# A change to a kernel

A Trainium2 kernel in Tile for eight cores. Each change is traced through the code before it is run; then its result is given, and at the end why.

## The inputs

From the reference program:

~~~python
kernel_name = 'mk_seq_preln_d1_jaxref_r4_8b9ab8'
~~~

The reference program's inputs, by name, type and shape, before any split over the cores:

~~~text
L0_attn_x: bfloat16 [2, 1024, 512]
L0_attn_Wq: bfloat16 [512, 64]
L0_attn_Wk: bfloat16 [512, 64]
L0_attn_Wv: bfloat16 [512, 128]
L0_attn_Wo: bfloat16 [128, 512]
L0_attn_Wb: bfloat16 [512, 64]
L0_attn_bb: bfloat16 [64]
L0_attn_Wd: bfloat16 [512, 64]
L0_attn_bd: bfloat16 [64]
L0_ffn_w1: bfloat16 [1408, 512]
L0_ffn_w2: bfloat16 [1408, 512]
L0_ffn_w3: bfloat16 [512, 1408]
~~~

## The kernel

This version passes the check below.

~~~python
import numpy as np
import ml_dtypes
from concourse import mybir
import concourse.bass as bass
from concourse.libnrt import PhysicalAddress, get_dma_mask_from_physical, logical_to_physical_core_id
A = mybir.AluOpType
F = mybir.ActivationFunctionType
ET = mybir.EngineType
BF = mybir.dt.bfloat16
F32 = mybir.dt.float32
F16 = mybir.dt.float16
I16 = mybir.dt.int16
U16 = mybir.dt.uint16
ALL8 = ("core_a", "core_b", "hbm")
EPS_LN = 1e-5
EPS_Q = 1e-8
NW = 1408 * 512
LEV = [64, 32, 16, 8, 4]
NLEV = len(LEV)
NCOL = 9
def input_shard_spec():
    return {
        "L0_attn_x": ("core_a", ("core_b", "hbm"), None),
        "L0_ffn_w1": (ALL8, None),
        "L0_ffn_w2": (ALL8, None),
        "L0_ffn_w3": (ALL8, None),
    }
def _tables():
    C = 128
    r = np.arange(C)[:, None]
    t = np.arange(C)[None, :]
    M = np.zeros((C, NCOL + 1, C), np.float32)
    M[:, 0] = -1.0 * (r <= t)
    for i, b in enumerate(LEV):
        mid = t // (2 * b) * 2 * b + b
        M[:, 1 + i] = -1.0 * np.where(t < mid, (r > t) & (r < mid), (r >= mid) & (r <= t))
    for j in range(3):
        M[:, 6 + j] = -1.0 * ((r <= t) & (r > 4 * (t // 4) + j))
    M[:, 9] = -1.0 * (r > t)
    mask = np.zeros((C, 3, C), np.float32)
    s = np.arange(C)[:, None]
    mask[:, 0] = (s // 4 == t // 4) & (s <= t)
    for i, b in ((1, 4), (2, 8)):
        mask[:, i] = (s // (2 * b) == t // (2 * b)) & (s % (2 * b) < b) & (t % (2 * b) >= b)
    return M.reshape(C, -1), mask.reshape(C, -1)
def kernel(tc, ins, outs):
    nc = tc.nc
    out = outs[0]
    G8 = [list(range(8))]
    x = ins["L0_attn_x"]
    M_np, mask_np = _tables()
    mt_d = nc.inline_tensor(M_np.astype(np.float16), name="mt")
    mk_d = nc.inline_tensor(mask_np.astype(np.float16), name="mk")
    id_d = nc.inline_tensor(np.eye(128, dtype=np.float32).astype(ml_dtypes.bfloat16), name="ident")
    cm_np = np.zeros((8, 128, 5), np.float32)
    for c in range(8):
        m = [1.0 if j < c % 4 else 0.0 for j in range(3)]
        cm_np[c, :] = [1 - m[1], 1 - m[2], m[0], m[1], m[2]]
    cm_d = nc.inline_tensor(cm_np, name="coremask")
    v, s, pe, gp, sy = nc.vector, nc.scalar, nc.tensor, nc.gpsimd, nc.sync
    with tc.sbuf_pool(name="sb", bufs=1) as sb, tc.psum_pool(name="ps", bufs=1) as ps:
        def T(shape, dt, name):
            return sb.tile(shape, dt, name=name)
        def P(tag, shape=None, dt=F32, name=None):
            return ps.tile(shape or [128, 512], dt, name=name or tag, tag=tag)
        MP = [(0, 4), (4, 8), (8, 11)]
        KP = [(0, 6), (6, 11)]
        gall = T([128, 8, 4], F32, "gall")
        sall = T([128, 8, 130], BF, "sall")
        w12all = [T([128, 8, (b - a) * 128], BF, f"w12all{i}") for i, (a, b) in enumerate(MP)]
        w3all = [T([128, 8, (b - a) * 64], BF, f"w3all{i}") for i, (a, b) in enumerate(KP)]
        land = [T([128, 8, 512], BF, "land0"), T([128, 8, 256], BF, "land1"), T([128, 8, 256], BF, "land2")]
        shared = [gall, sall] + w12all + w3all + land
        with tc.collective(replica_groups=G8, shared_outs=[t[:] for t in shared], sems=13) as cc, \
                tc.manual_schedule(engines={ET.PE, ET.Activation, ET.DVE, ET.SP}):
            sem = iter(cc.sems)
            def bcast(dst, src):
                h = next(sem)
                inc = cc.remote_dma_broadcast_einops(dst[:], src, remote_sem=h, repeat="R p f -> S p R f")
                cc.wait_inc(h, inc, acquire=[dst[:]])
            s.preload_act_table_set("natural_log_exp_and_others")
            x_sb = T([128, 2, 512], BF, "x_sb")
            W3 = T([128, 3, 4, 64], BF, "W3")
            Wv = T([128, 4, 128], BF, "Wv")
            Wq = T([128, 4, 64], BF, "Wq")
            stage = T([128, 4, 64], BF, "stage_wb")
            v4 = lambda nm: ins[nm][:, :].rearrange("(p a) k -> p a k", a=4)
            w12 = [T([88, 2, 512], BF, f"w{i}s") for i in (1, 2)]
            w3s = T([64, 1408], BF, "w3s")
            Mt = T([128, 1280], F16, "Mt")
            mk = T([128, 384], F16, "mk")
            wo = T([128, 512], BF, "wo")
            cm = T([128, 5], F32, "cm")
            ident = T([128, 128], BF, "ident_sb")
            brow = T([128, 128], BF, "brow")
            bst = T([1, 64], BF, "bst")
            bdc = T([128, 1], BF, "bdc")
            top = T([128, 128], BF, "top")
            sy.dma_start(out=x_sb[:, 0, :], in_=x[0, 0:128, :])
            sy.dma_start(out=stage[:], in_=v4("L0_attn_Wb"))
            sy.dma_start(out=x_sb[:, 1, :], in_=x[0, 128:256, :])
            sy.dma_start(out=W3[:, 1], in_=v4("L0_attn_Wd"))
            sy.dma_start(out=W3[:, 2], in_=v4("L0_attn_Wk"))
            for i, nm in enumerate(("L0_ffn_w1", "L0_ffn_w2")):
                sy.dma_start(out=w12[i][:], in_=ins[nm][:, :].rearrange("(j p) d -> p j d", j=2))
            sy.dma_start(out=Wv[:], in_=v4("L0_attn_Wv"))
            sy.dma_start(out=w3s[:], in_=ins["L0_ffn_w3"][:, :])
            sy.dma_start(out=Mt[:], in_=mt_d[:, :])
            sy.dma_start(out=Wq[:], in_=v4("L0_attn_Wq"))
            sy.dma_start(out=wo[:], in_=ins["L0_attn_Wo"][:, :])
            pid_sp = sy.partition_id()
            sy.dma_start(out=cm[:], in_=cm_d[bass.ds(pid_sp, 1), :, :].rearrange("o p f -> (o p) f"))
            gp.dma_start(out=ident[:], in_=id_d[:, :])
            gp.dma_start(out=bst[:], in_=ins["L0_attn_bb"][:].rearrange("(o k) -> o k", o=1))
            gp.memset(brow[:], 0.0)
            gp.dma_start(out=brow[0:1, 64:128], in_=ins["L0_attn_bd"][:].rearrange("(o k) -> o k", o=1))
            gp.memset(top[:], 0.0)
            gp.memset(top[0:1, :], 1.0)
            ones = T([128, 128], BF, "ones")
            gp.memset(ones[:], 1.0)
            onesf = T([128, 128], F32, "onesf")
            gp.memset(onesf[:], 1.0)
            neg = T([128, 128], F16, "neg")
            gp.memset(neg[:], -1.0)
            gp.tensor_scalar(out=brow[0:1, 0:64], in0=bst[:], scalar1=-1.0, scalar2=None, op0=A.mult)
            gp.dma_start(out=mk[:], in_=mk_d[:, :])
            for c in range(2):
                gp.dma_start(out=bdc[c * 64:(c + 1) * 64, :], in_=ins["L0_attn_bd"][:].rearrange("(k o) -> k o", o=1))
            bdf = T([128, 1], F32, "bdf")
            gp.tensor_copy(bdf[:], bdc[:])
            kz = T([128, 516], BF, "kz")
            gp.memset(kz[:], 0.0)
            tl = T([128, 2], F32, "tl")
            gp.memset(tl[:], 1.0)
            dmy = T([128, 128], BF, "dmy")
            v.memset(dmy[:], 0.0)
            epst = T([128, 1], F32, "epst")
            v.memset(epst[:], EPS_LN)
            gpart = T([128, 4], F32, "gpart")
            v.memset(gpart[:], 0.0)
            s_send = T([128, 130], BF, "s_send")
            v.memset(s_send[:, 128:130], 0.0)
            pid_v = v.partition_id()
            base_v = (pid_v // 4) * 4
            s.activation(W3[:, 0], stage[:], F.Copy, scale=-1.0)
            def fill(dst, n):
                for _ in range(n):
                    pe.matmul(dst[:, 0:128], lhsT=dmy[:], rhs=dmy[:], start=True, stop=True)
            fill(P("b4", name="DM"), 37)
            def stats(src, tag):
                st = T([128, 6], F32, "st" + tag)
                v.bn_stats(st[:], src)
                mv = T([128, 2], F32, "mv" + tag)
                return lambda: (v.bn_aggr(mv[:], st[:]), mv)[1]
            def rstd(mv, tag):
                lv = T([128, 1], F32, "lv" + tag)
                s.activation(lv[:], mv[:, 1:2], F.Ln, bias=epst[:])
                rs = T([128, 1], F32, "rs" + tag)
                s.activation(rs[:], lv[:], F.Exp, scale=-0.5)
                return rs
            xT = T([128, 4, 256], BF, "xT")
            hx = T([128, 2, 512], BF, "hx")
            tpx = [P("b3", [128, 4, 128], BF, "tpx0"), P("b7", [128, 4, 128], BF, "tpx1")]
            TM = [P(f"b{c}", name=f"TM{c}") for c in range(2)]
            KM = P("b4", name="KM")
            V = P("b2", name="V")
            def xpose(c):
                for a in range(4):
                    pe.transpose(tpx[c][:, a, :], hx[:, c, :].rearrange("p (d a) -> p a d", a=4)[:, a, :], ident[:])
            def proj(c):
                cs = slice(c * 128, (c + 1) * 128)
                for a in range(4):
                    pe.matmul(TM[c][:, 0:192], lhsT=xT[:, a, cs], rhs=W3[:, :, a, :], start=(a == 0), stop=False)
                pe.matmul(TM[c][:, 0:128], lhsT=top[:], rhs=brow[:], start=False, stop=True)
            def projv(c):
                cs = slice(c * 128, (c + 1) * 128)
                for a in range(4):
                    pe.matmul(V[:, c * 128:(c + 1) * 128], lhsT=xT[:, a, cs], rhs=Wv[:, a, :], start=(a == 0), stop=(a == 3))
            def projk(c, g, w):
                cs = slice(c * 128, (c + 1) * 128)
                o = KM[c * 64:(c + 1) * 64, g * 128:(g + 1) * 128]
                for a in range(4):
                    pe.matmul(o, lhsT=w[:, a, :], rhs=xT[:, a, cs], start=(a == 0), stop=(a == 3))
            def apply(dst, src, mv, rs):
                v.tensor_scalar(out=dst, in0=src, scalar1=mv[:, 0:1], scalar2=rs[:], op0=A.subtract, op1=A.mult)
            ab = T([88, 2, 1024], BF, "ab")
            ab3 = T([64, 1408], BF, "ab3")
            def absw(dst, src):
                v.tensor_scalar(out=dst.bitcast(U16), in0=src.bitcast(U16), scalar1=0x7FFF, scalar2=None, op0=A.bitwise_and)
            raw12 = T([128, 1408], BF, "raw12")
            raw3 = T([128, 11, 64], BF, "raw3")
            tpw = {}
            def wpose(i):
                if i < 2:
                    tp = tpw[i] = P(f"b{5 + i}", [128, 4, 176], BF, f"tpw{i}")
                    for k in range(4):
                        for j in range(2):
                            pe.transpose(tp[:, k, j * 88:(j + 1) * 88], w12[i][:, j, k * 128:(k + 1) * 128], ident[0:88, 0:88])
                else:
                    tp = tpw[2] = P("b4", [128, 11, 64], BF, "tpw3")
                    for m in range(11):
                        pe.transpose(tp[:, m, :], w3s[:, m:1408:11], ident[0:64, 0:64])
            def wevac(i, p, f):
                a, b = MP[p]
                o = raw12[:, a * 128:b * 128].rearrange("p (q m w k) -> p w k q m", q=16, w=2, k=4)[:, i]
                f(o, tpw[i][:].rearrange("p k (q m) -> p k q m", m=11)[:, :, :, a:b])
            e = T([128, 2, 128], F32, "e")
            u = T([128, 2, 128], F32, "u")
            l = T([128, 2, 128], F32, "l")
            L = T([128, 2, 64], F16, "L")
            Lf = L[:].rearrange("p c k -> p (c k)")
            dtm = T([128, 2, 64], F32, "dtm")
            dk = T([128, 2, 64], F32, "dk")
            vsb = T([128, 2, 128], BF, "vsb")
            ek = T([128, 128], F32, "ek")
            uk = T([128, 128], F32, "uk")
            lk = T([128, 128], F32, "lk")
            def sp_u(dst, src):
                v.tensor_scalar(out=dst, in0=src, scalar1=1e18, scalar2=1.0, op0=A.min, op1=A.add)
            def sp_L(c):
                v.scalar_tensor_tensor(out=L[:, c], in0=TM[c][:, 0:64], scalar=6.0e4, in1=l[:, c, 0:64], op0=A.min, op1=A.max)
            def sp_d(c):
                v.tensor_tensor(out=dtm[:, c], in0=TM[c][:, 64:128], in1=l[:, c, 64:128], op=A.max)
            f0 = stats(x_sb[:, 0], "a0")
            mv0 = f0()
            f1 = stats(x_sb[:, 1], "a1")
            rs0 = rstd(mv0, "a0")
            mv1 = f1()
            rs1 = rstd(mv1, "a1")
            apply(hx[:, 0], x_sb[:, 0], mv0, rs0)
            xpose(0)
            wpose(0)
            apply(hx[:, 1], x_sb[:, 1], mv1, rs1)
            xpose(1)
            absw(ab[:, 0], w12[0][:].rearrange("p j d -> p (j d)"))
            s.copy(xT[:, :, 0:128], tpx[0][:])
            absw(ab[:, 1], w12[1][:].rearrange("p j d -> p (j d)"))
            wpose(1)
            v.tensor_copy(xT[:, :, 128:256], tpx[1][:])
            proj(0)
            proj(1)
            for p in range(3):
                wevac(0, p, s.copy)
            absw(ab3[:], w3s[:])
            s.activation(e[:, 0], TM[0][:, 0:128], F.Exp)
            wevac(1, 0, s.copy)
            projv(0)
            projv(1)
            sp_u(u[:, 0], e[:, 0])
            s.activation(l[:, 0], u[:, 0], F.Ln)
            for c in range(2):
                projk(c, 2, W3[:, 1])
            s.activation(e[:, 1], TM[1][:, 0:128], F.Exp)
            sp_L(0)
            GP = P("b3", name="GP")
            for i in range(2):
                for k in range(8):
                    pe.matmul(GP[:, i:i + 1], lhsT=ab[:, i, k * 128:(k + 1) * 128], rhs=ones[0:88, 0:1], start=(k == 0), stop=(k == 7))
            for k in range(11):
                pe.matmul(GP[:, 2:3], lhsT=ab3[:, k * 128:(k + 1) * 128], rhs=ones[0:64, 0:1], start=(k == 0), stop=(k == 10))
            sp_u(u[:, 1], e[:, 1])
            s.activation(l[:, 1], u[:, 1], F.Ln)
            s.copy(vsb[:], V[:, 0:256].rearrange("p (c d) -> p c d", c=2))
            sp_d(0)
            sp_L(1)
            s.activation(ek[:], KM[:, 256:384], F.Exp, bias=bdf[:])
            v.tensor_tensor(out=dk[:, 0], in0=TM[0][:, 128:192], in1=dtm[:, 0], op=A.mult)
            sp_u(uk[:], ek[:])
            v.tensor_copy(gpart[:, 0:3], GP[:, 0:3])
            bcast(gall, gpart[:])
            sp_d(1)
            s.activation(lk[:], uk[:], F.Ln)
            sfx = Mt[:, 1152:1280]
            SU = P("b7", name="SU")
            pe.matmul(SU[:, 64:128], lhsT=sfx, rhs=L[:, 1, :], start=True, stop=True)
            pe.matmul(SU[:, 128:192], lhsT=sfx, rhs=L[:, 0, :], start=True, stop=True)
            pe.matmul(SU[:, 0:64], lhsT=sfx, rhs=L[:, 0, :], start=True, stop=False)
            pe.matmul(SU[:, 0:64], lhsT=neg[:], rhs=L[:, 1, :], start=False, stop=True)
            for h in range(2):
                hs = slice(h * 64, h * 64 + 64)
                pe.matmul(SU[hs, 192:193], lhsT=L[:, 0, :], rhs=neg[:, 0:1], start=True, stop=False)
                pe.matmul(SU[hs, 192:193], lhsT=L[:, 1, :], rhs=neg[:, 0:1], start=False, stop=True)
            pe.matmul(SU[64:128, 193:194], lhsT=L[:, 0, :], rhs=neg[:, 0:1], start=True, stop=True)
            v.tensor_tensor(out=dk[:, 1], in0=TM[1][:, 128:192], in1=dtm[:, 1], op=A.mult)
            DA = P("b5", name="DA")
            pe.matmul(DA[:], lhsT=Lf, rhs=Mt[:, 512:1024], start=True, stop=True)
            es = T([128, 192], F32, "es")
            s.activation(es[:], SU[:, 0:192], F.Exp)
            s.activation(s_send[:, 128:129], SU[:, 192:193], F.Exp)
            s.activation(tl[64:128, 0:1], SU[64:128, 193:194], F.Exp)
            for c in range(2):
                projk(c, 1, W3[:, 2])
            ks = T([128, 192], BF, "ks")
            v.tensor_tensor(out=ks[:, 0:128], in0=es[:, 0:128], in1=dk[:].rearrange("p c k -> p (c k)"), op=A.mult)
            v.tensor_tensor(out=ks[:, 128:192], in0=es[:, 128:192], in1=dk[:, 0], op=A.mult)
            dkm = T([128, 128], F32, "dkm")
            dkb = T([128, 128], BF, "dkb")
            v.scalar_tensor_tensor(out=dkm[:], in0=KM[:, 256:384], scalar=bdf[:], in1=lk[:], op0=A.add, op1=A.max)
            E = T([128, NCOL, 128], BF, "E")
            Ef = E[:].rearrange("p n t -> p (n t)")
            s.activation(Ef[:, 512:1024], DA[:], F.Exp)
            ST = P("b3", name="ST")
            for h in range(2):
                hs = slice(h * 64, h * 64 + 64)
                for c in range(2):
                    pe.matmul(ST[hs, 0:128], lhsT=ks[:, c * 64:(c + 1) * 64], rhs=vsb[:, c, :], start=(c == 0), stop=(c == 1))
            pe.matmul(ST[64:128, 128:256], lhsT=ks[:, 128:192], rhs=vsb[:, 0, :], start=True, stop=True)
            for c in range(2):
                projk(c, 0, Wq)
            D2 = P("b2", name="D2")
            pe.matmul(D2[:, 0:128], lhsT=Lf, rhs=Mt[:, 1024:1152], start=True, stop=True)
            GA = P("b7", name="GA")[:, 0:32]
            pe.matmul(GA, lhsT=onesf[:], rhs=gall[:].rearrange("p r f -> p (r f)"), start=True, stop=True)
            DB = P("b0", name="DB")
            pe.matmul(DB[:], lhsT=Lf, rhs=Mt[:, 0:512], start=True, stop=True)
            v.tensor_tensor(out=dkb[:], in0=KM[:, 128:256], in1=dkm[:], op=A.mult)
            v.tensor_copy(s_send[:, 0:128], ST[:, 0:128])
            bcast(sall, s_send[:])
            wevac(1, 1, s.copy)
            wevac(1, 2, s.copy)
            v.tensor_copy(kz[:].rearrange("p (j s) -> p j s", s=129)[:, :, 0:128:4], dkb[:].rearrange("p (t j) -> p j t", j=4))
            qb = T([128, 128], BF, "qb")
            s.copy(qb[:], KM[:, 0:128])
            s.activation(Ef[:, 1024:1152], D2[:, 0:128], F.Exp)
            s.activation(Ef[:, 0:512], DB[:], F.Exp)
            S0 = T([128, 128], BF, "S0")
            s.copy(S0[64:128], ST[64:128, 128:256])
            gam = T([128, 4], F32, "gam")
            inv = T([128, 4], F32, "inv")
            v.tensor_reduce(out=gam[:], in_=GA.rearrange("p (r f) -> p f r", r=8), axis=mybir.AxisListType.X, op=A.add)
            cp = T([128, 3], F32, "cp")
            v.tensor_scalar(out=cp[:], in0=cm[:, 2:5], scalar1=tl[:, 0:1], scalar2=None, op0=A.mult)
            v.tensor_scalar(out=inv[:], in0=gam[:], scalar1=1.0 / NW, scalar2=EPS_Q, op0=A.mult, op1=A.add)
            v.reciprocal(inv[:], inv[:])
            SC, OT, Y = {}, {}, {}
            for c in range(2):
                SC[c] = P("b1" if c else "b5", name=f"SC{c}")
            Q = T([128, NCOL, 128], BF, "Q")
            K = T([128, NLEV, 128], BF, "K")
            def qmul(a, b):
                v.tensor_tensor(out=Q[:, a:b], in0=E[:, a:b], in1=qb[:].unsqueeze(1).to_broadcast([128, b - a, 128]), op=A.mult)
            def kmul(a, b):
                v.tensor_tensor(out=K[:, a:b], in0=E[:, 1 + a:1 + b], in1=dkb[:].unsqueeze(1).to_broadcast([128, b - a, 128]), op=A.mult)
            qmul(4, 9)
            kmul(3, 5)
            q12 = T([128, 176, 2, 4], I16, "q12")
            q3 = T([128, 704], I16, "q3")
            s12 = T([128, 1408], BF, "s12")
            s3 = T([128, 704], BF, "s3")
            r12 = raw12[:].rearrange("p (i w k) -> p i w k", w=2, k=4)
            q12f = q12[:].rearrange("p i w k -> p (i w k)")
            def quant(p0, p1):
                a, b = MP[p0][0] * 16, MP[p1 - 1][1] * 16
                for w in range(2):
                    v.tensor_scalar(out=q12[:, a:b, w, :], in0=r12[:, a:b, w, :], scalar1=inv[:, w:w + 1], scalar2=1.0, op0=A.mult, op1=A.min)
                v.tensor_scalar(out=s12[:, 8 * a:8 * b], in0=q12f[:, 8 * a:8 * b], scalar1=-1.0, scalar2=None, op0=A.max)
                for i in range(p0, p1):
                    bcast(w12all[i], s12[:, MP[i][0] * 128:MP[i][1] * 128])
            qmul(0, 4)
            kmul(0, 3)
            quant(0, 1)
            am = T([128, 2, 512], BF, "am")
            def score_a(c):
                rows = slice(c * 64, (c + 1) * 64)
                S = SC[c]
                for j in range(4):
                    rhs = qb[rows, :] if j == 3 else Q[rows, 6 + j, :]
                    pe.matmul(S[:, 0:128], lhsT=kz[rows, j * 128:(j + 1) * 128], rhs=rhs, start=(j == 0), stop=(j == 3))
                for i, li in ((1, 4), (2, 3)):
                    pe.matmul(S[:, i * 128:(i + 1) * 128], lhsT=K[rows, li, :], rhs=Q[rows, 1 + li, :], start=True, stop=True)
            def score_b(c):
                rows = slice(c * 64, (c + 1) * 64)
                S = SC[c]
                for li in range(3):
                    b = LEV[li]
                    for p0 in range(0, 128, 2 * b):
                        pe.matmul(S[p0:p0 + b, 384 + p0 + b:384 + p0 + 2 * b], lhsT=K[rows, li, p0:p0 + b], rhs=Q[rows, 1 + li, p0 + b:p0 + 2 * b], start=True, stop=True)
            def attend(c, lo, hi):
                o = OT[c][:, 0:128]
                for i in range(lo, hi):
                    pe.matmul(o, lhsT=vsb[:, c, :], rhs=am[:, c, i * 128:(i + 1) * 128], start=(i == 0), stop=False)
            Qw = T([128, 2, 128], BF, "Qw")
            Qc = T([128, 3, 128], BF, "Qc")
            def incoming(c):
                rows = slice(c * 64, (c + 1) * 64)
                o = OT[c][:, 0:128]
                for j in (2, 1, 0):
                    rhs = Qc[rows, 2] if j == 2 else Qw[rows, j]
                    pe.matmul(o, lhsT=Sl[rows, j, :], rhs=rhs, start=False, stop=(j == 0))
            oT = T([128, 256], BF, "oT")
            def wo_mm(c):
                pe.matmul(Y[c][:], lhsT=oT[:, c * 128:(c + 1) * 128], rhs=wo[:], start=False, stop=True)
            for c in range(2):
                fill(SC[c][:, 384:512], 1)
            score_a(0)
            score_b(0)
            for j in range(3):
                s.activation(Qc[:, j], Q[:, 0], F.Copy, scale=cp[:, j:j + 1])
            wpose(2)
            v.tensor_tensor(out=am[:, 0, 0:384], in0=SC[0][:, 0:384], in1=mk[:], op=A.mult)
            s.copy(am[:, 0, 384:512], SC[0][:, 384:512])
            OT[0] = P("b2", name="OT0")
            attend(0, 0, 4)
            score_a(1)
            score_b(1)
            tt = T([128, 2], F32, "tt")
            v.tensor_tensor(out=tt[:], in0=sall[:, bass.ds(base_v + 1, 2), 128], in1=cm[:, 0:2], op=A.max)
            Sl = T([128, 3, 128], BF, "Sl")
            v.tensor_copy(Sl[:], sall[:, bass.ds(base_v, 3), 0:128])
            v.tensor_scalar(out=Qw[:, 1], in0=Qc[:, 1], scalar1=tt[:, 1:2], scalar2=None, op0=A.mult)
            v.tensor_scalar(out=Qw[:, 0], in0=Qc[:, 0], scalar1=tt[:, 0:1], scalar2=tt[:, 1:2], op0=A.mult, op1=A.mult)
            Y[0] = P("b0", name="Y0")
            pe.matmul(Y[0][:], lhsT=ident[:], rhs=x_sb[:, 0, :], start=True, stop=False)
            incoming(0)
            s.copy(oT[:, 0:128], OT[0][:, 0:128])
            wo_mm(0)
            v.tensor_tensor(out=am[:, 1, 0:384], in0=SC[1][:, 0:384], in1=mk[:], op=A.mult)
            s.copy(am[:, 1, 384:512], SC[1][:, 384:512])
            s.copy(raw3[:], tpw[2][:])
            quant(1, 3)
            OT[1] = P("b4", name="OT1")
            Y[1] = P("b6", name="Y1")
            pe.matmul(Y[1][:], lhsT=ident[:], rhs=x_sb[:, 1, :], start=True, stop=False)
            attend(1, 0, 4)
            pe.matmul(OT[1][:, 0:128], lhsT=S0[64:128], rhs=Q[64:128, 0, :], start=False, stop=False)
            incoming(1)
            ysb = T([128, 2, 512], F32, "ysb")
            f0 = stats(Y[0][:], "b0")
            mv0 = f0()
            s.copy(oT[:, 128:256], OT[1][:, 0:128])
            s.copy(ysb[:, 0], Y[0][:])
            rs0 = rstd(mv0, "b0")
            wo_mm(1)
            f1 = stats(Y[1][:], "b1")
            hy = T([128, 2, 512], BF, "hy")
            x2T = T([128, 2, 4, 128], BF, "x2T")
            tpy = [P("b3", [128, 4, 128], BF, "tpy0"), P("b7", [128, 4, 128], BF, "tpy1")]
            def ypose(c):
                for a in range(4):
                    pe.transpose(tpy[c][:, a, :], hy[:, c, a * 128:(a + 1) * 128], ident[:])
            fill(P("b5", name="DM2"), 24)
            for h in range(2):
                hs = slice(h * 256, h * 256 + 256)
                apply(hy[:, 0, hs], ysb[:, 0, hs], mv0, rs0)
            ypose(0)
            mv1 = f1()
            s.copy(ysb[:, 1], Y[1][:])
            rs1 = rstd(mv1, "b1")
            v.tensor_copy(x2T[:, 0], tpy[0][:])
            s.preload_act_table_set("sigmoid_and_others")
            apply(hy[:, 1], ysb[:, 1], mv1, rs1)
            v.tensor_scalar(out=q3[:], in0=raw3[:].rearrange("p m h -> p (m h)"), scalar1=inv[:, 2:3], scalar2=1.0, op0=A.mult, op1=A.min)
            v.tensor_scalar(out=s3[:], in0=q3[:], scalar1=-1.0, scalar2=None, op0=A.max)
            for i in range(len(KP)):
                bcast(w3all[i], s3[:, KP[i][0] * 64:KP[i][1] * 64])
            hid = T([128, 2, 11, 128], BF, "hid")
            GR = [(0, 2), (2, 4), (4, 6), (6, 8), (8, 10), (10, 11)]
            XB = [5, 2, 1, 0]
            xn = [0]
            def up(c, g):
                m0, m1 = GR[g]
                n = m1 - m0
                X = P(f"b{XB[xn[0] % 4]}", [128, 2, 2, 128], F32, f"X{c}_{g}")
                xn[0] += 1
                for w in range(2):
                    for m in range(m0, m1):
                        pi = [i for i, (a, b) in enumerate(MP) if a <= m < b][0]
                        st8 = (MP[pi][1] - MP[pi][0]) * 8
                        wv = w12all[pi][:].rearrange("p r f -> p (r f)").rearrange("p (c s) -> p s c", s=st8)
                        for k in range(4):
                            pe.matmul(X[:, w, m - m0, :], lhsT=wv[:, (m - MP[pi][0]) * 8 + w * 4 + k, :], rhs=x2T[:, c, k, :], start=(k == 0), stop=(k == 3))
                sg = sb.tile([128, 2, 128], F32, name="sg", tag="sg", bufs=3)
                s.activation(sg[:, 0:n], X[:, 0, 0:n], F.Sigmoid)
                v.tensor_tensor(out=hid[:, c, m0:m1, :], in0=X[:, 1, 0:n], in1=sg[:, 0:n], op=A.mult)
            def down(c, d0, d1):
                for m in range(11):
                    pi = [i for i, (a, b) in enumerate(KP) if a <= m < b][0]
                    wv = w3all[pi][:].rearrange("p r (m d) -> p m r d", d=64)
                    pe.matmul(Z[c][:, d0 * 64:d1 * 64], lhsT=hid[:, c, m, :], rhs=wv[:, m - KP[pi][0], d0:d1], start=(m == 0), stop=(m == 10))
            def settle(c, d0, d1):
                v.tensor_tensor(out=zsb[:, c, d0:d1], in0=Z[c][:, d0:d1], in1=ysb[:, c, d0:d1], op=A.add)
            zsb = T([128, 2, 512], BF, "zsb")
            Z = {}
            for g in range(2):
                up(0, g)
            ypose(1)
            s.copy(x2T[:, 1], tpy[1][:])
            for g in range(2, 6):
                up(0, g)
            for g in range(2):
                up(1, g)
            Z[0] = P("b3", name="Z0")
            down(0, 0, 8)
            settle(0, 0, 512)
            for g in range(2, 6):
                up(1, g)
            Z[1] = P("b7", name="Z1")
            for h in range(2):
                down(1, 4 * h, 4 * h + 4)
                settle(1, h * 256, h * 256 + 256)
            psem = list(sem)[:6]
            ov = out[:, :, :].rearrange("b t d -> (b t) d").rearrange("(r c p) d -> c p r d", c=2, p=128)
            pieces = [(0, 0, 512), (1, 0, 256), (1, 256, 512)]
            for arm in tc.SwitchCoreId([ET.Pool, ET.SP], n=128):
                r = arm.logical % 8
                phys = [logical_to_physical_core_id(arm.logical - r + q, arm.node_id_4, trn_type="TRN2") for q in range(8)]
                masks = [get_dma_mask_from_physical(p, phys[0]) for p in phys]
                pa = PhysicalAddress.from_phys(phys[0], node_id=arm.node_id_4)
                for i, (c, d0, d1) in enumerate(pieces):
                    if r:
                        cc.remote_dma(land[i][:, r, :], zsb[:, c, d0:d1], remote_sem=psem[2 * i + (r >= 4)], pid=pa.pnc, routing_id=pa.rid, dma_engine_mask=masks[r])
                    else:
                        sy.dma_start(out=ov[c][:, 0, d0:d1], in_=zsb[:, c, d0:d1])
                        for h, (a, b) in enumerate(((1, 4), (4, 8))):
                            cc.wait_inc(psem[2 * i + h], sum(bin(masks[q]).count("1") for q in range(a, b)), acquire=[land[i][:, a:b]])
                            sy.dma_start(out=ov[c][:, a:b, d0:d1], in_=land[i][:, a:b])
~~~

## The check

Each version is built for the chip and then run in the instruction-level simulator with its race detector on. The run must end, and the outputs must be finite and agree with the reference within bounds. A version can fail by a data race, a semaphore race, a deadlock, NaN or inf, wrong values, a read of memory that it has not written, or a refusal by the build. The simulator fills memory that was never written with NaN and refuses most reads of bytes that still belong to an earlier tile. Tile gives a tile its slot at its first write; tiles of one tag take their slots in the order in which the code first writes them, while other ready work may be reordered; a deadlock over slots is found when the kernel is built. The race detector takes semaphore waits and drains, with what follows from them, as order. Queue order serves between TensorE's matmuls and transposes, except in the row-tile case below; on another engine it does not order a compute instruction's write after an earlier compute instruction's read, whatever the distance. It also counts as data races, when nothing orders them, two engines on one PSUM bank and 32-partition quadrant, reads included; two matmuls from different row tiles of one tiling mode into one bank and quadrant; and two Pool instructions in which different Q7 cores both read or both write the same 16 partitions, the cores being counted from each operand's start partition. A wait on an engine's compute instruction covers its earlier compute instructions. Most reads of SBUF or PSUM bytes last written under another tensor's name are refused, padding included.

## Change 1, to the kernel above

~~~diff
--- before.py
+++ after.py
@@ -197,7 +197,7 @@
                         for j in range(2):
                             pe.transpose(tp[:, k, j * 88:(j + 1) * 88], w12[i][:, j, k * 128:(k + 1) * 128], ident[0:88, 0:88])
                 else:
-                    tp = tpw[2] = P("b4", [128, 11, 64], BF, "tpw3")
+                    tp = tpw[2] = P("b3", [128, 11, 64], BF, "tpw3")
                     for m in range(11):
                         pe.transpose(tp[:, m, :], w3s[:, m:1408:11], ident[0:64, 0:64])
             def wevac(i, p, f):
@@ -235,7 +235,12 @@
             absw(ab[:, 0], w12[0][:].rearrange("p j d -> p (j d)"))
             s.copy(xT[:, :, 0:128], tpx[0][:])
             absw(ab[:, 1], w12[1][:].rearrange("p j d -> p (j d)"))
-            wpose(1)
+            GP = P("b3", name="GP")
+            def magsum(i):
+                src, n, k1 = (ab[:, i], 88, 8) if i < 2 else (ab3, 64, 11)
+                for k in range(k1):
+                    pe.matmul(GP[:, i:i + 1], lhsT=src[:, k * 128:(k + 1) * 128], rhs=ones[0:n, 0:1], start=(k == 0), stop=(k == k1 - 1))
+            magsum(0)
             v.tensor_copy(xT[:, :, 128:256], tpx[1][:])
             proj(0)
             proj(1)
@@ -243,33 +248,25 @@
                 wevac(0, p, s.copy)
             absw(ab3[:], w3s[:])
             s.activation(e[:, 0], TM[0][:, 0:128], F.Exp)
-            wevac(1, 0, s.copy)
+            s.activation(e[:, 1], TM[1][:, 0:128], F.Exp)
             projv(0)
             projv(1)
             sp_u(u[:, 0], e[:, 0])
             s.activation(l[:, 0], u[:, 0], F.Ln)
-            for c in range(2):
-                projk(c, 2, W3[:, 1])
-            s.activation(e[:, 1], TM[1][:, 0:128], F.Exp)
-            sp_L(0)
-            GP = P("b3", name="GP")
-            for i in range(2):
-                for k in range(8):
-                    pe.matmul(GP[:, i:i + 1], lhsT=ab[:, i, k * 128:(k + 1) * 128], rhs=ones[0:88, 0:1], start=(k == 0), stop=(k == 7))
-            for k in range(11):
-                pe.matmul(GP[:, 2:3], lhsT=ab3[:, k * 128:(k + 1) * 128], rhs=ones[0:64, 0:1], start=(k == 0), stop=(k == 10))
             sp_u(u[:, 1], e[:, 1])
             s.activation(l[:, 1], u[:, 1], F.Ln)
+            for c in range(2):
+                projk(c, 2, W3[:, 1])
+            sp_L(0)
+            sp_L(1)
             s.copy(vsb[:], V[:, 0:256].rearrange("p (c d) -> p c d", c=2))
+            magsum(1)
+            magsum(2)
             sp_d(0)
-            sp_L(1)
+            sp_d(1)
             s.activation(ek[:], KM[:, 256:384], F.Exp, bias=bdf[:])
-            v.tensor_tensor(out=dk[:, 0], in0=TM[0][:, 128:192], in1=dtm[:, 0], op=A.mult)
-            sp_u(uk[:], ek[:])
-            v.tensor_copy(gpart[:, 0:3], GP[:, 0:3])
-            bcast(gall, gpart[:])
-            sp_d(1)
-            s.activation(lk[:], uk[:], F.Ln)
+            for c in range(2):
+                v.tensor_tensor(out=dk[:, c], in0=TM[c][:, 128:192], in1=dtm[:, c], op=A.mult)
             sfx = Mt[:, 1152:1280]
             SU = P("b7", name="SU")
             pe.matmul(SU[:, 64:128], lhsT=sfx, rhs=L[:, 1, :], start=True, stop=True)
@@ -281,15 +278,18 @@
                 pe.matmul(SU[hs, 192:193], lhsT=L[:, 0, :], rhs=neg[:, 0:1], start=True, stop=False)
                 pe.matmul(SU[hs, 192:193], lhsT=L[:, 1, :], rhs=neg[:, 0:1], start=False, stop=True)
             pe.matmul(SU[64:128, 193:194], lhsT=L[:, 0, :], rhs=neg[:, 0:1], start=True, stop=True)
-            v.tensor_tensor(out=dk[:, 1], in0=TM[1][:, 128:192], in1=dtm[:, 1], op=A.mult)
-            DA = P("b5", name="DA")
-            pe.matmul(DA[:], lhsT=Lf, rhs=Mt[:, 512:1024], start=True, stop=True)
+            v.tensor_copy(gpart[:, 0:3], GP[:, 0:3])
+            bcast(gall, gpart[:])
+            sp_u(uk[:], ek[:])
             es = T([128, 192], F32, "es")
             s.activation(es[:], SU[:, 0:192], F.Exp)
             s.activation(s_send[:, 128:129], SU[:, 192:193], F.Exp)
             s.activation(tl[64:128, 0:1], SU[64:128, 193:194], F.Exp)
+            s.activation(lk[:], uk[:], F.Ln)
             for c in range(2):
                 projk(c, 1, W3[:, 2])
+            DA = P("b5", name="DA")
+            pe.matmul(DA[:], lhsT=Lf, rhs=Mt[:, 512:1024], start=True, stop=True)
             ks = T([128, 192], BF, "ks")
             v.tensor_tensor(out=ks[:, 0:128], in0=es[:, 0:128], in1=dk[:].rearrange("p c k -> p (c k)"), op=A.mult)
             v.tensor_tensor(out=ks[:, 128:192], in0=es[:, 128:192], in1=dk[:, 0], op=A.mult)
@@ -309,29 +309,19 @@
                 projk(c, 0, Wq)
             D2 = P("b2", name="D2")
             pe.matmul(D2[:, 0:128], lhsT=Lf, rhs=Mt[:, 1024:1152], start=True, stop=True)
-            GA = P("b7", name="GA")[:, 0:32]
-            pe.matmul(GA, lhsT=onesf[:], rhs=gall[:].rearrange("p r f -> p (r f)"), start=True, stop=True)
             DB = P("b0", name="DB")
             pe.matmul(DB[:], lhsT=Lf, rhs=Mt[:, 0:512], start=True, stop=True)
             v.tensor_tensor(out=dkb[:], in0=KM[:, 128:256], in1=dkm[:], op=A.mult)
             v.tensor_copy(s_send[:, 0:128], ST[:, 0:128])
             bcast(sall, s_send[:])
-            wevac(1, 1, s.copy)
-            wevac(1, 2, s.copy)
             v.tensor_copy(kz[:].rearrange("p (j s) -> p j s", s=129)[:, :, 0:128:4], dkb[:].rearrange("p (t j) -> p j t", j=4))
             qb = T([128, 128], BF, "qb")
             s.copy(qb[:], KM[:, 0:128])
             s.activation(Ef[:, 1024:1152], D2[:, 0:128], F.Exp)
             s.activation(Ef[:, 0:512], DB[:], F.Exp)
-            S0 = T([128, 128], BF, "S0")
-            s.copy(S0[64:128], ST[64:128, 128:256])
-            gam = T([128, 4], F32, "gam")
-            inv = T([128, 4], F32, "inv")
-            v.tensor_reduce(out=gam[:], in_=GA.rearrange("p (r f) -> p f r", r=8), axis=mybir.AxisListType.X, op=A.add)
-            cp = T([128, 3], F32, "cp")
-            v.tensor_scalar(out=cp[:], in0=cm[:, 2:5], scalar1=tl[:, 0:1], scalar2=None, op0=A.mult)
-            v.tensor_scalar(out=inv[:], in0=gam[:], scalar1=1.0 / NW, scalar2=EPS_Q, op0=A.mult, op1=A.add)
-            v.reciprocal(inv[:], inv[:])
+            wpose(1)
+            GA = P("b7", name="GA")[:, 0:32]
+            pe.matmul(GA, lhsT=onesf[:], rhs=gall[:].rearrange("p r f -> p (r f)"), start=True, stop=True)
             SC, OT, Y = {}, {}, {}
             for c in range(2):
                 SC[c] = P("b1" if c else "b5", name=f"SC{c}")
@@ -341,33 +331,38 @@
                 v.tensor_tensor(out=Q[:, a:b], in0=E[:, a:b], in1=qb[:].unsqueeze(1).to_broadcast([128, b - a, 128]), op=A.mult)
             def kmul(a, b):
                 v.tensor_tensor(out=K[:, a:b], in0=E[:, 1 + a:1 + b], in1=dkb[:].unsqueeze(1).to_broadcast([128, b - a, 128]), op=A.mult)
+            cp = T([128, 3], F32, "cp")
+            v.tensor_scalar(out=cp[:], in0=cm[:, 2:5], scalar1=tl[:, 0:1], scalar2=None, op0=A.mult)
             qmul(4, 9)
             kmul(3, 5)
+            gam = T([128, 4], F32, "gam")
+            inv = T([128, 4], F32, "inv")
+            v.tensor_reduce(out=gam[:], in_=GA.rearrange("p (r f) -> p f r", r=8), axis=mybir.AxisListType.X, op=A.add)
+            qmul(0, 4)
+            v.tensor_scalar(out=inv[:], in0=gam[:], scalar1=1.0 / NW, scalar2=EPS_Q, op0=A.mult, op1=A.add)
+            kmul(0, 3)
+            v.reciprocal(inv[:], inv[:])
+            for p in range(3):
+                wevac(1, p, s.copy)
+            S0 = T([128, 128], BF, "S0")
+            s.copy(S0[64:128], ST[64:128, 128:256])
             q12 = T([128, 176, 2, 4], I16, "q12")
             q3 = T([128, 704], I16, "q3")
             s12 = T([128, 1408], BF, "s12")
             s3 = T([128, 704], BF, "s3")
             r12 = raw12[:].rearrange("p (i w k) -> p i w k", w=2, k=4)
             q12f = q12[:].rearrange("p i w k -> p (i w k)")
-            def quant(p0, p1):
-                a, b = MP[p0][0] * 16, MP[p1 - 1][1] * 16
-                for w in range(2):
-                    v.tensor_scalar(out=q12[:, a:b, w, :], in0=r12[:, a:b, w, :], scalar1=inv[:, w:w + 1], scalar2=1.0, op0=A.mult, op1=A.min)
-                v.tensor_scalar(out=s12[:, 8 * a:8 * b], in0=q12f[:, 8 * a:8 * b], scalar1=-1.0, scalar2=None, op0=A.max)
-                for i in range(p0, p1):
-                    bcast(w12all[i], s12[:, MP[i][0] * 128:MP[i][1] * 128])
-            qmul(0, 4)
-            kmul(0, 3)
-            quant(0, 1)
             am = T([128, 2, 512], BF, "am")
-            def score_a(c):
-                rows = slice(c * 64, (c + 1) * 64)
-                S = SC[c]
+            def score_a():
                 for j in range(4):
-                    rhs = qb[rows, :] if j == 3 else Q[rows, 6 + j, :]
-                    pe.matmul(S[:, 0:128], lhsT=kz[rows, j * 128:(j + 1) * 128], rhs=rhs, start=(j == 0), stop=(j == 3))
+                    for c in range(2):
+                        rows = slice(c * 64, (c + 1) * 64)
+                        rhs = qb[rows, :] if j == 3 else Q[rows, 6 + j, :]
+                        pe.matmul(SC[c][:, 0:128], lhsT=kz[rows, j * 128:(j + 1) * 128], rhs=rhs, start=(j == 0), stop=(j == 3))
                 for i, li in ((1, 4), (2, 3)):
-                    pe.matmul(S[:, i * 128:(i + 1) * 128], lhsT=K[rows, li, :], rhs=Q[rows, 1 + li, :], start=True, stop=True)
+                    for c in range(2):
+                        rows = slice(c * 64, (c + 1) * 64)
+                        pe.matmul(SC[c][:, i * 128:(i + 1) * 128], lhsT=K[rows, li, :], rhs=Q[rows, 1 + li, :], start=True, stop=True)
             def score_b(c):
                 rows = slice(c * 64, (c + 1) * 64)
                 S = SC[c]
@@ -392,63 +387,76 @@
                 pe.matmul(Y[c][:], lhsT=oT[:, c * 128:(c + 1) * 128], rhs=wo[:], start=False, stop=True)
             for c in range(2):
                 fill(SC[c][:, 384:512], 1)
-            score_a(0)
+            score_a()
+            for c in range(2):
+                Y[c] = P("b6" if c else "b0", name=f"Y{c}")
+            pe.matmul(Y[0][:], lhsT=ident[:], rhs=x_sb[:, 0, :], start=True, stop=False)
             score_b(0)
+            score_b(1)
             for j in range(3):
                 s.activation(Qc[:, j], Q[:, 0], F.Copy, scale=cp[:, j:j + 1])
             wpose(2)
+            def quant_a(p0, p1):
+                a, b = MP[p0][0] * 16, MP[p1 - 1][1] * 16
+                for w in range(2):
+                    v.tensor_scalar(out=q12[:, a:b, w, :], in0=r12[:, a:b, w, :], scalar1=inv[:, w:w + 1], scalar2=1.0, op0=A.mult, op1=A.min)
+            def quant_b(p0, p1):
+                a, b = MP[p0][0] * 16, MP[p1 - 1][1] * 16
+                v.tensor_scalar(out=s12[:, 8 * a:8 * b], in0=q12f[:, 8 * a:8 * b], scalar1=-1.0, scalar2=None, op0=A.max)
+                for i in range(p0, p1):
+                    bcast(w12all[i], s12[:, MP[i][0] * 128:MP[i][1] * 128])
+            quant_a(0, 1)
             v.tensor_tensor(out=am[:, 0, 0:384], in0=SC[0][:, 0:384], in1=mk[:], op=A.mult)
             s.copy(am[:, 0, 384:512], SC[0][:, 384:512])
+            quant_b(0, 1)
             OT[0] = P("b2", name="OT0")
             attend(0, 0, 4)
-            score_a(1)
-            score_b(1)
             tt = T([128, 2], F32, "tt")
             v.tensor_tensor(out=tt[:], in0=sall[:, bass.ds(base_v + 1, 2), 128], in1=cm[:, 0:2], op=A.max)
             Sl = T([128, 3, 128], BF, "Sl")
             v.tensor_copy(Sl[:], sall[:, bass.ds(base_v, 3), 0:128])
             v.tensor_scalar(out=Qw[:, 1], in0=Qc[:, 1], scalar1=tt[:, 1:2], scalar2=None, op0=A.mult)
             v.tensor_scalar(out=Qw[:, 0], in0=Qc[:, 0], scalar1=tt[:, 0:1], scalar2=tt[:, 1:2], op0=A.mult, op1=A.mult)
-            Y[0] = P("b0", name="Y0")
-            pe.matmul(Y[0][:], lhsT=ident[:], rhs=x_sb[:, 0, :], start=True, stop=False)
             incoming(0)
             s.copy(oT[:, 0:128], OT[0][:, 0:128])
+            pe.matmul(Y[1][:], lhsT=ident[:], rhs=x_sb[:, 1, :], start=True, stop=False)
             wo_mm(0)
             v.tensor_tensor(out=am[:, 1, 0:384], in0=SC[1][:, 0:384], in1=mk[:], op=A.mult)
             s.copy(am[:, 1, 384:512], SC[1][:, 384:512])
             s.copy(raw3[:], tpw[2][:])
-            quant(1, 3)
+            quant_a(1, 3)
             OT[1] = P("b4", name="OT1")
-            Y[1] = P("b6", name="Y1")
-            pe.matmul(Y[1][:], lhsT=ident[:], rhs=x_sb[:, 1, :], start=True, stop=False)
             attend(1, 0, 4)
             pe.matmul(OT[1][:, 0:128], lhsT=S0[64:128], rhs=Q[64:128, 0, :], start=False, stop=False)
             incoming(1)
             ysb = T([128, 2, 512], F32, "ysb")
             f0 = stats(Y[0][:], "b0")
             mv0 = f0()
+            quant_b(1, 3)
             s.copy(oT[:, 128:256], OT[1][:, 0:128])
-            s.copy(ysb[:, 0], Y[0][:])
             rs0 = rstd(mv0, "b0")
             wo_mm(1)
-            f1 = stats(Y[1][:], "b1")
             hy = T([128, 2, 512], BF, "hy")
             x2T = T([128, 2, 4, 128], BF, "x2T")
             tpy = [P("b3", [128, 4, 128], BF, "tpy0"), P("b7", [128, 4, 128], BF, "tpy1")]
             def ypose(c):
                 for a in range(4):
                     pe.transpose(tpy[c][:, a, :], hy[:, c, a * 128:(a + 1) * 128], ident[:])
-            fill(P("b5", name="DM2"), 24)
-            for h in range(2):
-                hs = slice(h * 256, h * 256 + 256)
-                apply(hy[:, 0, hs], ysb[:, 0, hs], mv0, rs0)
+            def halves(c, mv, rs):
+                for h in range(2):
+                    hs = slice(h * 256, h * 256 + 256)
+                    apply(hy[:, c, hs], Y[c][:, hs], mv, rs)
+            fill(P("b5", name="DM2"), 14)
+            halves(0, mv0, rs0)
             ypose(0)
+            f1 = stats(Y[1][:], "b1")
+            v.tensor_copy(x2T[:, 0], tpy[0][:])
             mv1 = f1()
+            rs1 = rstd(mv1, "b1")
+            s.preload_act_table_set("sigmoid_and_others")
+            halves(1, mv1, rs1)
+            s.copy(ysb[:, 0], Y[0][:])
             s.copy(ysb[:, 1], Y[1][:])
-            rs1 = rstd(mv1, "b1")
-            v.tensor_copy(x2T[:, 0], tpy[0][:])
-            s.preload_act_table_set("sigmoid_and_others")
-            apply(hy[:, 1], ysb[:, 1], mv1, rs1)
             v.tensor_scalar(out=q3[:], in0=raw3[:].rearrange("p m h -> p (m h)"), scalar1=inv[:, 2:3], scalar2=1.0, op0=A.mult, op1=A.min)
             v.tensor_scalar(out=s3[:], in0=q3[:], scalar1=-1.0, scalar2=None, op0=A.max)
             for i in range(len(KP)):
~~~

### Trace

1. Hunks in order.
 - `tpw3` moves from tag b4 to b3.
 - `wpose(1)` leaves its early place. `GP` (b3) is first written there by `magsum(0)`.
 - ACT and DVE softplus work is reordered. `projk(c, 2, ...)` comes later, and `magsum(1)` and `magsum(2)` come after the `vsb` copy.
 - The `gpart` copy and `bcast(gall)` move after the SU matmuls. `lk` and `DA` move later.
 - `wpose(1)` (b6) and `GA` (b7) move after `bcast(sall)`, and the three `wevac(1, p)` calls follow.
 - `gam`, `inv` and `cp` are interleaved with `qmul`/`kmul`.
 - `score_a` interleaves both c. `Y0` and `Y1` are declared and first written earlier. `quant` is split into `quant_a` and `quant_b`.
 - `halves` reads `Y[c]` in PSUM, the `ysb` copies move later, and the DM2 fill drops to 14.

2. Does b3 still have a workable chain? First writes run: tpx0 (`xpose(0)`), GP (`magsum(0)`), ST, tpw3 (`wpose(2)`), tpy0, Z0.
 - GP needs the tpx0 reader `s.copy(xT[:, :, 0:128], tpx[0][:])`, traced two lines earlier and dependent only on `xpose(0)`.
 - ST needs `v.tensor_copy(gpart[:, 0:3], GP[:, 0:3])`, which on DVE stands before `ks`, an input of ST.
 - tpw3 needs both ST readers. `s_send` is on DVE before `kz`, and `s.copy(S0[64:128], ...)` is on ACT after `wevac(1, 2)`. `wevac(1, p)` needs only `wpose(1)`, which PE issues before GA and hence before `wpose(2)`.
 - tpy0 needs `s.copy(raw3[:], tpw[2][:])`, which ACT issues before the oT1 copy. PE reaches `ypose(0)` after `wo_mm(1)`, which itself needs oT1.
 No cycle on b3. tpw3 takes 11 x 64 x 2 = 1408 bytes, inside one bank.

3. The other tags:
 - b4: DM, KM, OT1. KM's last readers `dkb` and `qb` precede `attend(1)`'s inputs.
 - b5: tpw0, DA, SC0, DM2, X. DA waits for the `wevac(0, p)` calls, which are early on ACT. SC0 waits for the `Ef[:, 512:1024]` Exp. DM2 waits for the two `am[:, 0]` readers.
 - b6: tpw1, then Y1 at the matmul between `incoming(0)` and `wo_mm(0)`. The `wevac(1, p)` calls are already done on ACT before the oT copy.
 - b0: TM0, DB, Y0, X. Y0's matmul after `score_a()` waits for the `Ef[:, 0:512]` Exp, which `qmul(0, 4)` also needs.
 - b7: tpx1, SU, GA, tpy1, Z1. SU's readers `es`, `s_send[:, 128:129]` and `tl` are issued before GA. `gam` releases GA.
 - b1 and b2: TM1 to SC1 to X, V to D2 to OT0 to X, each with its readers earlier in every queue.

4. Does splitting GP's three groups over time lose a sum? `magsum(0)` finishes with k=7 before `magsum(1)` starts. A later `start=True` clears bits, not data, by the Trainium skill's page on PSUM, and no group is open across another. Columns 0, 1 and 2 are each written on 128 partitions (M=128) before the `gpart` copy. Operands: `ab[:, 0]` is written by `absw` before `magsum(0)`, and `ab[:, 1]` and `ab3` before `magsum(1)` and `magsum(2)`. For i=2 the tuple gives `(ab3, 64, 11)`, so 11 x 128 = 1408 columns, exact.

5. The softplus chain. ACT runs e0, e1, l0, l1, vsb, ek, es, s_send, tl, lk. DVE runs u0, u1, L0, L1, d0, d1, dk0, dk1, gpart, uk, ks, dkm. Could ACT at `es` and DVE at `uk` block each other? `es` needs SU, which needs L0 and L1, earlier on DVE. `uk` needs `ek`, which precedes `es` on ACT. `lk` follows `uk`, and DVE at `ks` needs `es`, already ahead of `lk`. On PE, `magsum(1)` and `magsum(2)` precede SU and need only `absw` results. KM: ek reads columns 256:384 before `projk(c, 1)` writes, `dkm` reads before `projk(c, 0)`, and `qb` follows. The sequence moves forward everywhere.

6. Collectives. The order of `next(sem)` stays gall, sall, w12all[0], w12all[1], w12all[2], w3all[0], w3all[1]. That is 7 of 13, leaving six for `psem`. GA now stands after `bcast(sall)`. `s_send` depends on nothing from `gall`, so every core sends both before needing either. `Sl` reads `sall` after its `wait_inc` with acquire.

7. Row tiles in `score_a`. For j=0, c=0 uses rows 0:64 into SC0 (b5), and c=1 uses rows 64:128 into SC1 (b1). The same holds for j=3 and for i=1 and 2. Could two row tiles of one mode meet in one bank? The bank follows c along with the row tile, so they never share one. The accumulation over j in b5 is not disturbed by the b1 starts between. `score_b(0)` and `score_b(1)` keep the same pairing. Y0's open group in b0 meets no other start before `wo_mm(0)`.

8. Data for quantisation. `raw12` gets both w halves for all p before `quant_a(0, 1)`: `wevac(0, p)` early, `wevac(1, p)` after `wpose(1)`. `inv` has gone through `gam`, the scale and the reciprocal before use, with `qmul`/`kmul` between. `quant_a(1, 3)` fills rows 64:176 before `quant_b(1, 3)` reads columns 512:1408. `cp` reads `tl`: rows 64:128 of column 0 come from ACT and rows 0:64 from the memset.

9. The tail. `halves` passes `Y[c][:, hs]` as the one PSUM tensor input with [128,1] SBUF scalars and a bf16 SBUF output, which is legal for VectorE. Does the ACT `ysb` copy collide with DVE reading `Y[c]` in the same bank? Both access one tile, and same-bank pairs of two engines within a tensor are serialised, with `halves(1)` traced first. DVE never waits on `ysb` until `settle`. X on b0 first appears at `up(0, 3)`; it waits for the Y0 copy, which ACT issues before any sigmoid. Copy after `preload_act_table_set("sigmoid_and_others")` is covered: the Trainium skill's ScalarE page says copy is in every set. `rs1` (Ln, Exp) stays before the preload.

10. Order at the end: `f1` needs `wo_mm(1)`, which PE issues before DM2 and `ypose(0)`. `wo_mm(1)` needs oT1, on ACT ahead of `rs0`'s Ln. `ypose(0)` needs `halves(0)`, which needs `mv0` and `rs0`. DVE's `f1` comes after `halves(0)`. No loop forms. `settle` reads the whole of `ysb`, written by two full copies.

11. No fault has emerged. The riskiest new access is the direct DVE read of `Y[c]` beside the moved ACT copy `s.copy(ysb[:, 0], Y[0][:])`; it is closed by same-tile bank tracking. Next is tpw3 in b3, closed by the `S0` copy standing before the `Qc` activations. The forecast is that the version passes.

Verdict before the run: it passes the check (chance of passing: 87 in 100).

### Result

The version passed the check.

## Why change 1 passed

A near version deadlocked:

~~~text
concourse.bass_interp.DeadlockException: Deadlock detected!
Tile OT1_529 (needed by I-530, InstMatmult from kernel.py::376) is waiting for a slot of tag 'b4' of pool 'ps' (bufs=1); all of that tag's slots are held by tpw3_489.
If the tiles on a line above must be live at the same time, raise bufs= for their tag or give some of them another tag.
Core 0, ins I-531, InstMatmult from kernel.py::376 deadlocked waiting for instruction I-530, InstMatmult from kernel.py::376 to start in instruction I-531
Core 0, ins I-532, InstMatmult from kernel.py::376 deadlocked waiting for instruction I-531, InstMatmult from kernel.py::376 to start in instruction I-532
[cut]
~~~

From that version to this one:

~~~diff
--- before.py
+++ after.py
@@ -198,5 +198,5 @@
                             pe.transpose(tp[:, k, j * 88:(j + 1) * 88], w12[i][:, j, k * 128:(k + 1) * 128], ident[0:88, 0:88])
                 else:
-                    tp = tpw[2] = P("b4", [128, 11, 64], BF, "tpw3")
+                    tp = tpw[2] = P("b3", [128, 11, 64], BF, "tpw3")
                     for m in range(11):
                         pe.transpose(tp[:, m, :], w3s[:, m:1408:11], ident[0:64, 0:64])
@@ -424,4 +424,5 @@
             v.tensor_tensor(out=am[:, 1, 0:384], in0=SC[1][:, 0:384], in1=mk[:], op=A.mult)
             s.copy(am[:, 1, 384:512], SC[1][:, 384:512])
+            s.copy(raw3[:], tpw[2][:])
             quant_a(1, 3)
             OT[1] = P("b4", name="OT1")
@@ -448,5 +449,4 @@
             fill(P("b5", name="DM2"), 14)
             halves(0, mv0, rs0)
-            s.copy(raw3[:], tpw[2][:])
             ypose(0)
             f1 = stats(Y[1][:], "b1")
~~~

The place that could most easily break is the life of `tpw3`. Its slot is freed only by `s.copy(raw3[:], tpw[2][:])`, so the next tile of its tag must not be needed by anything ahead of that copy on ScalarE. The rule comes from the message: a tile waits while its tag's one slot (`bufs=1`) is held.

In the near version `tpw3` held `b4`, and the message says `OT1_529` waited for it. There the `raw3` copy stood after `halves(0, mv0, rs0)`. On ScalarE, kept in written order by `manual_schedule`, that is behind `s.copy(oT[:, 128:256], OT[1][:, 0:128])`. That copy needs OT1, OT1 needs `b4`, and `b4` needs the `raw3` copy: a cycle. The message names the slot and its holder; the ScalarE part is read from the code.

Here `tpw3` has tag `b3`, so the next tile there is `tpy0`, first written at `ypose(0)`. The `raw3` copy also stands before `quant_a(1, 3)`, ahead of the oT copy, so it waits for nothing later. `b4` now carries only `DM`, `KM` and `OT1`. By the code either edit alone breaks this cycle; neither was run alone. The starting kernel kept `tpw3` in `b4`, protected by its `raw3` copy before `OT[1]`.

On a chip. No chip run of this version is shown, and a pass in the simulator leaves that open.

The trace in hindsight. Step 2 decided it: it listed the `b3` order and placed the `raw3` copy ahead of the oT copy on ScalarE. Step 3 recorded that `b4` holds only `DM`, `KM` and `OT1`.

Step 5 is false in "need only `absw` results": `magsum` also reads `ones[0:n, 0:1]`, written by `gp.memset(ones[:], 1.0)` early on, so the conclusion stands.

The recounts hold: 11 x 64 x 2 = 1408 bytes, seven semaphores of 13 used, and the first X on `b0` at `up(0, 3)`.

The pass settles the open doubts, in the simulator, over the split `GP` sums and the direct VectorE reads of `Y[c]`. Step 11 ranked those reads above the slot of `tpw3`, where the near version broke.

To carry over. When a PSUM tile changes tag, or the copy that frees it moves, in a hand-ordered schedule with `bufs=1`, find the next tile of that tag and check that nothing ahead of the freeing copy on its engine needs that tile.
